# A change to a kernel

A Trainium2 kernel in Tile. Each change is traced through the code before it is run; then its result is given, and at the end why.

## The inputs

From the reference program:

~~~python
kernel_name = 'mk_gps_d2_gnn_r16_9b443a'
~~~

The reference program's inputs, by name, type and shape:

~~~text
x: float32 [625, 1024]
src: int32 [10000]
dst: int32 [10000]
L0_gnn_rms_w: float32 [1024]
L0_gnn_W_down: float32 [1024, 256]
L0_gnn_Wl: float32 [256, 256]
L0_gnn_Wr: float32 [256, 256]
L0_gnn_att: float32 [4, 64]
L0_gnn_W_up: float32 [256, 1024]
L0_mix_W_q: float32 [1024, 1024]
L0_mix_b_q: float32 [1024]
L0_mix_W_k: float32 [1024, 1024]
L0_mix_b_k: float32 [1024]
L0_mix_W_v: float32 [1024, 1024]
L0_mix_b_v: float32 [1024]
L0_mix_W_o: float32 [1024, 1024]
L0_mix_b_o: float32 [1024]
L0_ffn_w_gate: float32 [256, 1024]
L0_ffn_w_up: float32 [256, 1024]
L0_ffn_w_down: float32 [1024, 256]
L1_gnn_W_self0: float32 [1024, 1024]
L1_gnn_W_neigh0: float32 [1024, 1024]
L1_gnn_b0: float32 [1024]
L1_gnn_W_self1: float32 [1024, 1024]
L1_gnn_W_neigh1: float32 [1024, 1024]
L1_gnn_b1: float32 [1024]
L1_mix_Wq: float32 [1024, 1024]
L1_mix_bq: float32 [1024]
L1_mix_Wk: float32 [1024, 1024]
L1_mix_bk: float32 [1024]
L1_mix_Wv: float32 [1024, 1024]
L1_mix_bv: float32 [1024]
L1_mix_Wo: float32 [1024, 1024]
L1_mix_bo: float32 [1024]
L1_ffn_g1: float32 [1024]
L1_ffn_g2: float32 [1024]
L1_ffn_Wq: float32 [1024, 1024]
L1_ffn_Wkc: float32 [256, 1024]
L1_ffn_Wvc: float32 [256, 1024]
L1_ffn_Wo: float32 [1024, 1024]
L1_ffn_Wr: float32 [8, 1024]
L1_ffn_expert_bias: float32 [8]
L1_ffn_sW1: float32 [1024, 1024]
L1_ffn_sW2: float32 [1024, 1024]
L1_ffn_sW3: float32 [1024, 1024]
L1_ffn_eW1: float32 [8, 1024, 1024]
L1_ffn_eW2: float32 [8, 1024, 1024]
L1_ffn_eW3: float32 [8, 1024, 1024]
~~~

## The kernel

This version passes the check below.

~~~python
from contextlib import ExitStack
import concourse.bass as bass
import concourse.tile as tile
from concourse import mybir
from concourse.masks import make_identity
from concourse._compat import with_exitstack
FP = mybir.dt.float32
BF = mybir.dt.bfloat16
HF = mybir.dt.float16
I32 = mybir.dt.int32
AF = mybir.ActivationFunctionType
ALU = mybir.AluOpType
AX = mybir.AxisListType
PSUM = bass.MemoryType.PSUM
DRAM = bass.MemoryType.DRAM
N = 625
NT = 5
P = 125
NP = 626
HN = 313
E = 10000
ET = E // P
D = 1024
KC = D // 128
NE = 8
MAGIC = 12582912.0
FAR = -1.0e30
@with_exitstack
def gps_kernel(ctx: ExitStack, tc: tile.TileContext, w: dict, out: bass.AP):
    nc = tc.nc
    const = ctx.enter_context(tc.tile_pool(name="const", bufs=1))
    psum = ctx.enter_context(tc.tile_pool(name="psum", bufs=2, space=PSUM))
    dram = ctx.enter_context(tc.tile_pool(name="dram", bufs=1, space=DRAM))
    def ps1(name):
        return psum.tile([128, 512], FP, tag="ps1", name=name, bufs=2)
    def ps2(name):
        return psum.tile([128, 2, 512], FP, tag="ps2", name=name, bufs=3)
    x = const.tile([P, NT, D], FP, name="x")
    nc.sync.dma_start(out=x, in_=w["x"].rearrange("(t p) d -> p t d", p=P))
    ident = const.tile([128, 128], FP, name="ident")
    make_identity(nc, ident)
    eps_ln = const.tile([128, 1], FP, name="eps_ln")
    nc.vector.memset(eps_ln, 1e-5)
    eps_6 = const.tile([128, 1], FP, name="eps_6")
    nc.vector.memset(eps_6, 1e-6)
    blockmask = const.tile([128, 128], FP, name="blockmask")
    nc.vector.memset(blockmask, 0.0)
    nc.vector.memset(blockmask[0:64, 0:64], 1.0)
    nc.vector.memset(blockmask[64:128, 64:128], 1.0)
    turn = [0]
    def copy(dst, src):
        turn[0] ^= 1
        if turn[0]:
            nc.vector.tensor_copy(dst, src)
        else:
            nc.scalar.activation(dst, src, AF.Copy)
    def rows(pool, src, lo, n, tag, bufs=2):
        t = pool.tile([P, n], FP, tag=tag, name=tag, bufs=bufs)
        nc.sync.dma_start(out=t, in_=src[:, lo:lo + n].to_broadcast([P, n]))
        return t
    class Half:
        def __init__(self, pool, src, c):
            v = src.rearrange("(k p) n -> p k n", p=128)
            self.parts = []
            for i in range(2):
                t = pool.tile([128, 4, 512], FP, tag="w", name="w")
                nc.sync.dma_start(out=t, in_=v[:, 4 * i:4 * i + 4, c * 512:(c + 1) * 512])
                self.parts.append(t)
        def __call__(self, k, lo=0, n=512):
            return self.parts[k // 4][:, k % 4, lo:lo + n]
    def group(dst, pairs):
        for i, (lhsT, rhs) in enumerate(pairs):
            nc.tensor.matmul(dst, lhsT=lhsT, rhs=rhs, start=(i == 0), stop=(i == len(pairs) - 1))
    def feat(name, pairs):
        p = ps2(name)
        for h in range(2):
            group(p[:, h, :HN], [(a, b[:, h * HN:(h + 1) * HN]) for a, b in pairs])
        return p[:, :, :HN]
    def halves(ap):
        return ap.rearrange("p (h n) -> p h n", h=2)
    def nodes(t):
        return slice(t * P, (t + 1) * P)
    def pad(T):
        nc.vector.memset(T[:, :, N:NP], 0.0)
    def transpose_in(T, t, src, finish=None):
        for h in range(2):
            p = ps1("ptr").rearrange("p (c n) -> p c n", c=4)
            for c in range(4):
                k = 4 * h + c
                nc.tensor.transpose(p[:, c, :P], src[:, k * 128:(k + 1) * 128], ident[:P, :P])
            dst = T[:, 4 * h:4 * h + 4, nodes(t)]
            if finish is None:
                copy(dst, p[:, :, :P])
            else:
                finish(dst, p[:, :, :P], h)
    def norm_stats(pool):
        mv = pool.tile([P, NT, 2], FP, name="mv")
        for t in range(NT):
            st = pool.tile([P, 2, 6], FP, tag="st", name="st", bufs=2)
            for h in range(2):
                nc.vector.bn_stats(st[:, h, :], x[:, t, h * 512:(h + 1) * 512])
            nc.vector.bn_aggr(mv[:, t, :], st)
        rstd = pool.tile([P, NT], FP, name="rstd")
        nc.scalar.activation(rstd, mv[:, :, 1], AF.Sqrt, bias=eps_ln[:P], scale=1.0)
        nc.vector.reciprocal(rstd, rstd)
        return mv, rstd
    def normed(dst, t, stats):
        mv, rstd = stats
        nc.vector.tensor_scalar(dst, x[:, t, :], mv[:, t, 0:1], rstd[:, t:t + 1],
                                op0=ALU.subtract, op1=ALU.mult)
    def rms(dst, src, scratch):
        nc.scalar.activation(scratch, src, AF.Square, accum_out=dst)
        nc.scalar.activation(dst, dst, AF.Sqrt, bias=eps_6[:P], scale=1.0 / D)
        nc.vector.reciprocal(dst, dst)
    def linear_attention(pool, wpool, mid, xnT, oT, Wq, bq, Wk, bk, Wv, bv):
        bq_t = pool.tile([128, KC], FP, name="bq_t")
        nc.sync.dma_start(out=bq_t, in_=bq)
        for c in range(2):
            wk, wv = Half(wpool, Wk, c), Half(wpool, Wv, c)
            bk_t = rows(pool, bk, c * 512, 512, "bk_t")
            bv_t = rows(pool, bv, c * 512, 512, "bv_t")
            kf = mid([P, NT, 512], "kf")
            v = mid([P, NT, 4, 129], "v")
            nc.vector.memset(v[:, :, :, 128:129], 1.0)
            for t in range(NT):
                pk = ps1("pk")
                group(pk[:P], [(xnT[:, k, nodes(t)], wk(k)) for k in range(KC)])
                kb = pool.tile([P, 512], FP, tag="kb", name="kb", bufs=2)
                nc.vector.tensor_tensor(kb, pk[:P], bk_t, op=ALU.add)
                ke = pool.tile([P, 512], FP, tag="ke", name="ke", bufs=2)
                nc.scalar.activation(ke, kb, AF.Exp)
                nc.scalar.activation(kb, kb, AF.Relu)
                nc.vector.scalar_tensor_tensor(kf[:, t, :], ke, 1.0, kb, op0=ALU.min, op1=ALU.add)
                pv = ps1("pv")
                group(pv[:P], [(xnT[:, k, nodes(t)], wv(k)) for k in range(KC)])
                nc.vector.tensor_tensor(v[:, t, :, 0:128],
                                        pv[:P].rearrange("p (a b) -> p a b", a=4),
                                        bv_t.rearrange("p (a b) -> p a b", a=4), op=ALU.add)
            kv = pool.tile([128, 4, 256], FP, tag="kv", name="kv", bufs=1)
            for a in range(4):
                pkv = ps1("pkv")
                group(pkv[:, :129], [(kf[:, t, a * 128:(a + 1) * 128], v[:, t, a, :])
                                     for t in range(NT)])
                nc.vector.tensor_tensor(kv[:, a, 0:128], pkv[:, 0:128], blockmask, op=ALU.mult)
                ks = pool.tile([128, 1], FP, tag="ks", name="ks", bufs=2)
                nc.vector.tensor_copy(ks, pkv[:, 128:129])
                nc.vector.tensor_scalar(kv[:, a, 128:256], blockmask, ks, None, op0=ALU.mult)
            wq = Half(wpool, Wq, c)
            for a in range(4):
                m = 4 * c + a
                pq = feat("pq", [(wq(k, a * 128, 128), xnT[:, k, :]) for k in range(KC)])
                qe = pool.tile([128, NP], FP, tag="qe", name="qe", bufs=2)
                nc.scalar.activation(halves(qe), pq, AF.Exp, bias=bq_t[:, m:m + 1])
                qf = pool.tile([128, NP], FP, tag="qf", name="qf", bufs=2)
                nc.scalar.activation(halves(qf), pq, AF.Relu, bias=bq_t[:, m:m + 1])
                nc.vector.scalar_tensor_tensor(qf, qe, 1.0, qf, op0=ALU.min, op1=ALU.add)
                pd = feat("pd", [(kv[:, a, 128:256], qf)])
                z = pool.tile([128, NP], FP, tag="qe", name="z", bufs=2)
                nc.vector.tensor_scalar(halves(z), pd, 1e-6, None, op0=ALU.add)
                nc.vector.reciprocal(z, z)
                po = feat("po", [(kv[:, a, 0:128], qf)])
                nc.vector.tensor_tensor(halves(oT[:, m, :]), po, halves(z), op=ALU.mult)
    graph = ctx.enter_context(ExitStack())
    gpool = graph.enter_context(tc.tile_pool(name="graph", bufs=1))
    CT = gpool.tile([P, NT, NP], FP, name="CT")
    with ExitStack() as st0:
        pool = st0.enter_context(tc.tile_pool(name="l0", bufs=1))
        wpool = st0.enter_context(tc.tile_pool(name="l0w", bufs=4))
        big = st0.enter_context(tc.tile_pool(name="l0b", bufs=2))
        midp = st0.enter_context(tc.tile_pool(name="l0m", bufs=3))
        def mid(shape, name):
            return midp.tile(shape, FP, tag="mid", name=name)
        si = pool.tile([P, ET], I32, name="si")
        di = pool.tile([P, ET], I32, name="di")
        nc.scalar.dma_start(out=si, in_=w["src"])
        nc.scalar.dma_start(out=di, in_=w["dst"])
        sf = pool.tile([P, ET], FP, name="sf")
        df = pool.tile([P, ET], FP, name="df")
        nc.vector.tensor_copy(sf, si)
        nc.vector.tensor_copy(df, di)
        at = pool.tile([P, ET + NT], I32, name="at")
        nc.vector.scalar_tensor_tensor(at[:, :ET], df, float(N), sf, op0=ALU.mult, op1=ALU.add)
        ids = pool.tile([P, NT], FP, name="ids")
        nc.gpsimd.iota(ids, pattern=[[P, NT]], base=0, channel_multiplier=1,
                       allow_small_or_imprecise_dtypes=True)
        nc.vector.tensor_scalar(at[:, ET:], ids, float(N + 1), None, op0=ALU.mult)
        places = pool.tile([P, NP], HF, name="places")
        nc.gpsimd.iota(places, pattern=[[1, NP]], base=0, channel_multiplier=0,
                       allow_small_or_imprecise_dtypes=True)
        scores = dram.tile([N * N, 4], FP, name="scores")
        far = mid([P, 4 * N], "far")
        nc.gpsimd.memset(far, FAR)
        sview = scores.rearrange("(t p s) h -> t p (s h)", t=NT, p=P)
        for t in range(NT):
            nc.scalar.dma_start(out=sview[t], in_=far)
        stats = norm_stats(pool)
        xnT = big.tile([128, KC, NP], FP, tag="big", name="xnT")
        pad(xnT)
        r0 = pool.tile([P, NT], FP, name="r0")
        for t in range(NT):
            xn = midp.tile([P, 2, D], FP, tag="mid", name="xn")
            normed(xn[:, 0, :], t, stats)
            rms(r0[:, t:t + 1], xn[:, 0, :], xn[:, 1, :])
            transpose_in(xnT, t, xn[:, 0, :])
        wd = wpool.tile([128, KC, 256], FP, tag="w", name="wd")
        nc.sync.dma_start(out=wd, in_=w["W_down"].rearrange("(k p) n -> p k n", p=128))
        rw = pool.tile([128, KC], FP, name="rw")
        nc.sync.dma_start(out=rw, in_=w["rms_w"])
        nc.vector.tensor_tensor(wd, wd, rw.unsqueeze(2).to_broadcast([128, KC, 256]), op=ALU.mult)
        wlr = wpool.tile([128, 2, 512], FP, tag="w", name="wlr")
        nc.sync.dma_start(out=wlr[:, :, 0:256], in_=w["gat_Wl"].rearrange("(k p) n -> p k n", p=128))
        nc.sync.dma_start(out=wlr[:, :, 256:512], in_=w["gat_Wr"].rearrange("(k p) n -> p k n", p=128))
        att = pool.tile([P, 256], FP, name="att")
        nc.sync.dma_start(out=att, in_=w["att"].to_broadcast([P, 256]))
        xlr = mid([P, NT, 512], "xlr")
        xl1 = pool.tile([P, NT, 4, 65], FP, name="xl1")
        nc.vector.memset(xl1[:, :, :, 64:65], 1.0)
        xl_d = dram.tile([N, 256], FP, name="xl_d")
        xr_d = dram.tile([N, 256], FP, name="xr_d")
        for t in range(NT):
            pd = ps1("pxd")
            group(pd[:P, :256], [(xnT[:, k, nodes(t)], wd[:, k, :]) for k in range(KC)])
            xd = pool.tile([P, 256], FP, tag="xd", name="xd", bufs=2)
            nc.vector.tensor_scalar(xd, pd[:P, :256], r0[:, t:t + 1], None, op0=ALU.mult)
            pt = ps1("pxdT").rearrange("p (c n) -> p c n", c=4)
            for c in range(2):
                nc.tensor.transpose(pt[:, c, :P], xd[:, c * 128:(c + 1) * 128], ident[:P, :P])
            xdT = pool.tile([128, 2, P], FP, tag="xdT", name="xdT", bufs=2)
            copy(xdT, pt[:, 0:2, :P])
            pl = ps1("plr")
            group(pl[:P], [(xdT[:, k, :], wlr[:, k, :]) for k in range(2)])
            copy(xlr[:, t, :], pl[:P])
            nc.vector.tensor_copy(xl1[:, t, :, 0:64],
                                  xlr[:, t, 0:256].rearrange("p (h e) -> p h e", h=4))
        nc.scalar.dma_start(out=xl_d.rearrange("(t p) e -> p t e", p=P), in_=xlr[:, :, 0:256])
        nc.scalar.dma_start(out=xr_d.rearrange("(t p) e -> p t e", p=P), in_=xlr[:, :, 256:512])
        es = pool.tile([P, ET + NT, 4], FP, name="es")
        def score(m, lo, n):
            nc.vector.scalar_tensor_tensor(m, m, 0.2, m, op0=ALU.mult, op1=ALU.max)
            nc.vector.tensor_tensor(m, m, att.unsqueeze(1).to_broadcast([P, n, 256]), op=ALU.mult)
            nc.vector.tensor_reduce(es[:, lo:lo + n, :], m.rearrange("p t (h e) -> p t h e", h=4),
                                    AX.X, ALU.add)
            for t in range(lo, lo + n):
                nc.gpsimd.indirect_dma_start(
                    out=scores[:, :], out_offset=bass.IndirectOffsetOnAxis(ap=at[:, t:t + 1], axis=0),
                    in_=es[:, t, :], in_offset=None)
        G = 4
        for g in range(0, ET, G):
            a = pool.tile([P, G, 256], FP, tag="ga", name="ga", bufs=2)
            b = pool.tile([P, G, 256], FP, tag="gb", name="gb", bufs=2)
            for j in range(G):
                nc.gpsimd.indirect_dma_start(
                    out=a[:, j, :], out_offset=None, in_=xl_d[:, :],
                    in_offset=bass.IndirectOffsetOnAxis(ap=si[:, g + j:g + j + 1], axis=0))
                nc.gpsimd.indirect_dma_start(
                    out=b[:, j, :], out_offset=None, in_=xr_d[:, :],
                    in_offset=bass.IndirectOffsetOnAxis(ap=di[:, g + j:g + j + 1], axis=0))
            nc.vector.tensor_tensor(a, a, b, op=ALU.add)
            score(a, g, G)
        for t in range(NT):
            m = pool.tile([P, 1, 256], FP, tag="xd", name="gs", bufs=2)
            nc.vector.tensor_tensor(m[:, 0, :], xlr[:, t, 0:256], xlr[:, t, 256:512], op=ALU.add)
            score(m, ET + t, 1)
        for lo in range(0, NT, 2):
            n = min(2, NT - lo)
            pc = [ps2("pct") for _ in range(n)]
            for t in range(ET):
                od = pool.tile([P, NP], BF, tag="od", name="od", bufs=2)
                nc.vector.tensor_scalar(od, places, df[:, t:t + 1], None, op0=ALU.is_equal)
                os = pool.tile([P, 2 * P], BF, tag="os", name="os", bufs=2)
                nc.vector.tensor_scalar(os[:, :n * P], places[:, lo * P:(lo + n) * P],
                                        sf[:, t:t + 1], None, op0=ALU.is_equal)
                for j in range(n):
                    for h in range(2):
                        nc.tensor.matmul(pc[j][:P, h, :HN], lhsT=os[:, nodes(j)],
                                         rhs=od[:, h * HN:(h + 1) * HN],
                                         start=(t == 0), stop=(t == ET - 1))
            for j in range(n):
                copy(halves(CT[:, lo + j, :]), pc[j][:P, :, :HN])
        for t in range(NT):
            nc.vector.tensor_tensor(CT[:, t, nodes(t)], CT[:, t, nodes(t)], ident[:P, :P], op=ALU.add)
        oT = big.tile([128, KC, NP], FP, tag="big", name="oT")
        linear_attention(pool, wpool, mid, xnT, oT, w["L0_Wq"], w["L0_bq"], w["L0_Wk"], w["L0_bk"],
                         w["L0_Wv"], w["L0_bv"])
        goT = pool.tile([128, 2, N], FP, name="goT")
        for t in range(NT):
            sc = mid([P, N, 4], "sc")
            nc.scalar.dma_start(out=sc.rearrange("p s h -> p (s h)"), in_=sview[t])
            mx = pool.tile([P, 4], FP, tag="mx", name="mx", bufs=2)
            nc.vector.tensor_reduce(mx, sc.rearrange("p s h -> p h s"), AX.X, ALU.max)
            nc.vector.tensor_scalar(mx, mx, -1.0, None, op0=ALU.mult)
            ex = mid([P, 4, N], "ex")
            for h in range(4):
                nc.scalar.activation(ex[:, h, :], sc[:, :, h], AF.Exp, bias=mx[:, h:h + 1], scale=1.0)
            pT = mid([P, NT, 4, P], "pT")
            for s in range(NT):
                pp = ps1("pexT").rearrange("p (h n) -> p h n", h=4)
                for h in range(4):
                    nc.tensor.transpose(pp[:P, h, :P], ex[:, h, nodes(s)], ident[:P, :P])
                nc.vector.tensor_tensor(pT[:, s], pp[:P, :, :P],
                                        CT[:, s, nodes(t)].unsqueeze(1).to_broadcast([P, 4, P]),
                                        op=ALU.mult)
            pg = ps1("pg")
            pg4 = pg[:, :260].rearrange("p (h e) -> p h e", h=4)
            for h in range(4):
                group(pg4[:P, h, :], [(pT[:, s, h, :], xl1[:, s, h, :]) for s in range(NT)])
            den = pool.tile([P, 4], FP, tag="den", name="den", bufs=2)
            nc.vector.tensor_scalar(den, pg4[:P, :, 64], 1e-16, None, op0=ALU.add)
            nc.vector.reciprocal(den, den)
            go = pool.tile([P, 4, 64], FP, tag="go", name="go", bufs=2)
            nc.vector.tensor_tensor(go, pg4[:P, :, 0:64],
                                    den.unsqueeze(2).to_broadcast([P, 4, 64]), op=ALU.mult)
            pt = ps1("pgoT").rearrange("p (c n) -> p c n", c=4)
            for c in range(2):
                nc.tensor.transpose(pt[:, c, :P], go.rearrange("p h e -> p (h e)")[:, c * 128:(c + 1) * 128],
                                    ident[:P, :P])
            copy(goT[:, :, nodes(t)], pt[:, 0:2, :P])
        for c in range(2):
            bo_t = rows(pool, w["L0_bo"], c * 512, 512, "bk_t")
            wo = Half(wpool, w["L0_Wo"], c)
            wu = wpool.tile([128, 2, 512], FP, tag="w", name="wu")
            nc.sync.dma_start(out=wu, in_=w["W_up"].rearrange("(k p) n -> p k n", p=128)[:, :, c * 512:(c + 1) * 512])
            for t in range(NT):
                xc = x[:, t, c * 512:(c + 1) * 512]
                nc.gpsimd.tensor_tensor(xc, xc, bo_t, op=ALU.add)
                pp = ps1("px1")
                group(pp[:P], [(oT[:, k, nodes(t)], wo(k)) for k in range(KC)]
                      + [(goT[:, k, nodes(t)], wu[:, k, :]) for k in range(2)])
                nc.vector.tensor_tensor(xc, pp[:P], xc, op=ALU.add)
    with ExitStack() as st1:
        pool = st1.enter_context(tc.tile_pool(name="q0", bufs=1))
        wgu = pool.tile([128, KC, 512], FP, name="wgu")
        nc.sync.dma_start(out=wgu[:, :, 0:256], in_=w["w_gate"].rearrange("(k p) n -> p k n", p=128))
        nc.sync.dma_start(out=wgu[:, :, 256:512], in_=w["w_up"].rearrange("(k p) n -> p k n", p=128))
        wdn = pool.tile([128, 2, D], FP, name="wdn")
        nc.sync.dma_start(out=wdn, in_=w["w_down"].rearrange("(k p) n -> p k n", p=128))
        part = pool.tile([128, 3], FP, name="part")
        views = [wgu[:, :, 0:256], wgu[:, :, 256:512], wdn]
        for i, v in enumerate(views):
            nc.vector.tensor_reduce(part[:, i:i + 1], v, AX.XY, ALU.add, apply_absolute_value=True)
        mean1 = pool.tile([128, 128], FP, name="mean1")
        nc.vector.memset(mean1, 1.0 / (256 * D))
        pm = ps1("pm")
        group(pm[:, 0:3], [(mean1, part)])
        wmean = pool.tile([128, 3], FP, name="wmean")
        nc.vector.tensor_scalar(wmean, pm[:, 0:3], 1e-5, None, op0=ALU.max)
        wscale = pool.tile([128, 3], FP, name="wscale")
        nc.vector.reciprocal(wscale, wmean)
        for i, v in enumerate(views):
            nc.vector.tensor_scalar(v, v, wscale[:, i:i + 1], 1.0, op0=ALU.mult, op1=ALU.min)
            nc.vector.tensor_scalar(v, v, -1.0, MAGIC, op0=ALU.max, op1=ALU.add)
            nc.vector.tensor_scalar(v, v, MAGIC, None, op0=ALU.subtract)
        def quantise(dst, src, r, tag):
            nc.vector.tensor_reduce(r, src, AX.X, ALU.max, apply_absolute_value=True)
            nc.vector.tensor_scalar(r, r, 1e-5, None, op0=ALU.max)
            s = pool.tile([P, 1], FP, tag=tag, name=tag, bufs=2)
            nc.vector.reciprocal(s, r)
            nc.vector.tensor_scalar(s, s, 127.0, None, op0=ALU.mult)
            nc.vector.tensor_scalar(r, r, 1.0 / 127.0, None, op0=ALU.mult)
            nc.vector.tensor_scalar(dst, src, s, 127.0, op0=ALU.mult, op1=ALU.min)
            nc.vector.tensor_scalar(dst, dst, -128.0, MAGIC, op0=ALU.max, op1=ALU.add)
        def unmagic(dst, src, h=0):
            nc.vector.tensor_scalar(dst, src, MAGIC, None, op0=ALU.subtract)
        stats = norm_stats(pool)
        qT = pool.tile([128, KC, N], FP, name="qT")
        rx = pool.tile([P, NT], FP, name="rx")
        rh = pool.tile([P, NT], FP, name="rh")
        for t in range(NT):
            xn = pool.tile([P, D], FP, tag="xn", name="xn", bufs=2)
            normed(xn, t, stats)
            quantise(xn, xn, rx[:, t:t + 1], "sx")
            transpose_in(qT, t, xn, unmagic)
        for t in range(NT):
            pgu = ps1("pgu")
            group(pgu[:P], [(qT[:, k, nodes(t)], wgu[:, k, :]) for k in range(KC)])
            rgu = pool.tile([P, 2], FP, tag="rgu", name="rgu", bufs=2)
            nc.vector.tensor_scalar(rgu, wmean[:P, 0:2], rx[:, t:t + 1], None, op0=ALU.mult)
            sg = pool.tile([P, 256], FP, tag="sg", name="sg", bufs=2)
            nc.scalar.activation(sg, pgu[:P, 0:256], AF.Sigmoid, scale=rgu[:, 0:1])
            nc.vector.scalar_tensor_tensor(sg, pgu[:P, 0:256], rgu[:, 0:1], sg, op0=ALU.mult, op1=ALU.mult)
            nc.vector.scalar_tensor_tensor(sg, pgu[:P, 256:512], rgu[:, 1:2], sg, op0=ALU.mult, op1=ALU.mult)
            quantise(sg, sg, rh[:, t:t + 1], "sh")
            pt = ps1("phT").rearrange("p (c n) -> p c n", c=4)
            for c in range(2):
                nc.tensor.transpose(pt[:, c, :P], sg[:, c * 128:(c + 1) * 128], ident[:P, :P])
            hT = pool.tile([128, 2, P], FP, tag="hT", name="hT", bufs=2)
            unmagic(hT, pt[:, 0:2, :P])
            rd = pool.tile([P, 1], FP, tag="rd", name="rd", bufs=2)
            nc.vector.tensor_scalar(rd, wmean[:P, 2:3], rh[:, t:t + 1], None, op0=ALU.mult)
            for c in range(2):
                pp = ps1("pdn")
                group(pp[:P], [(hT[:, k, :], wdn[:, k, c * 512:(c + 1) * 512]) for k in range(2)])
                xc = x[:, t, c * 512:(c + 1) * 512]
                nc.vector.scalar_tensor_tensor(xc, pp[:P], rd, xc, op0=ALU.mult, op1=ALU.add)
    with ExitStack() as st2:
        pool = st2.enter_context(tc.tile_pool(name="l1", bufs=1))
        wpool = st2.enter_context(tc.tile_pool(name="l1w", bufs=4))
        big = st2.enter_context(tc.tile_pool(name="l1b", bufs=4))
        midp = st2.enter_context(tc.tile_pool(name="l1m", bufs=2))
        def mid(shape, name):
            return midp.tile(shape, FP, tag="mid", name=name)
        def bigT(name):
            return big.tile([128, KC, NP], FP, tag="big", name=name)
        ones = pool.tile([P, P], FP, name="ones")
        nc.vector.memset(ones, 1.0)
        for t in range(NT):
            nc.vector.tensor_tensor(CT[:, t, nodes(t)], CT[:, t, nodes(t)], ident[:P, :P], op=ALU.subtract)
        pdeg = ps2("pdeg")
        for h in range(2):
            group(pdeg[:P, h, :HN], [(ones, CT[:, s, h * HN:(h + 1) * HN]) for s in range(NT)])
        dinv = pool.tile([P, NP], FP, name="dinv")
        nc.vector.tensor_scalar(halves(dinv), pdeg[:P, :, :HN], 1.0, None, op0=ALU.max)
        nc.vector.reciprocal(dinv, dinv)
        for s in range(NT):
            nc.vector.tensor_tensor(CT[:, s, :], CT[:, s, :], dinv, op=ALU.mult)
        b0_t = pool.tile([128, KC], FP, name="b0_t")
        nc.sync.dma_start(out=b0_t, in_=w["b0"])
        stats = norm_stats(pool)
        xn = big.tile([P, NT, D], FP, tag="big", name="xn", padded_shape=[P, NT, D])
        xnT = bigT("xnT")
        pad(xnT)
        for t in range(NT):
            normed(xn[:, t, :], t, stats)
            transpose_in(xnT, t, xn[:, t, :])
        meanT = bigT("meanT")
        for k in range(KC):
            pa = feat("pa", [(xn[:, s, k * 128:(k + 1) * 128], CT[:, s, :]) for s in range(NT)])
            copy(halves(meanT[:, k, :]), pa)
        hT = bigT("hT")
        for c in range(2):
            ws, wn = Half(wpool, w["W_self0"], c), Half(wpool, w["W_neigh0"], c)
            for a in range(4):
                m = 4 * c + a
                ph = feat("ph", [(ws(k, a * 128, 128), xnT[:, k, :]) for k in range(KC)]
                          + [(wn(k, a * 128, 128), meanT[:, k, :]) for k in range(KC)])
                nc.scalar.activation(halves(hT[:, m, :]), ph, AF.Relu, bias=b0_t[:, m:m + 1])
        z = big.tile([P, NT, D], FP, tag="big", name="z")
        for c in range(2):
            wn = Half(wpool, w["W_neigh1"], c)
            for t in range(NT):
                pz = ps1("pz")
                group(pz[:P], [(hT[:, k, nodes(t)], wn(k)) for k in range(KC)])
                copy(z[:, t, c * 512:(c + 1) * 512], pz[:P])
        oT = bigT("oT")
        linear_attention(pool, wpool, mid, xnT, oT, w["L1_Wq"], w["L1_bq"], w["L1_Wk"], w["L1_bk"],
                         w["L1_Wv"], w["L1_bv"])
        for c in range(2):
            b1_t = rows(pool, w["b1"], c * 512, 512, "b1_t", bufs=1)
            bo_t = rows(pool, w["L1_bo"], c * 512, 512, "bo_t", bufs=1)
            nc.vector.tensor_tensor(b1_t, b1_t, bo_t, op=ALU.add)
            ws, wo = Half(wpool, w["W_self1"], c), Half(wpool, w["L1_Wo"], c)
            for t in range(NT):
                xc = x[:, t, c * 512:(c + 1) * 512]
                nc.gpsimd.tensor_tensor(xc, xc, b1_t, op=ALU.add)
                pp = ps1("px3")
                group(pp[:P], [(hT[:, k, nodes(t)], ws(k)) for k in range(KC)]
                      + [(oT[:, k, nodes(t)], wo(k)) for k in range(KC)]
                      + [(CT[:, s, nodes(t)], z[:, s, c * 512:(c + 1) * 512]) for s in range(NT)])
                nc.vector.tensor_tensor(xc, pp[:P], xc, op=ALU.add)
    graph.close()
    pool = ctx.enter_context(tc.tile_pool(name="moe", bufs=1))
    wpool = ctx.enter_context(tc.tile_pool(name="moew", bufs=9))
    big = ctx.enter_context(tc.tile_pool(name="moeb", bufs=3))
    def bigT(name):
        return big.tile([128, KC, NP], FP, tag="big", name=name)
    g_t = pool.tile([128, 2, KC], FP, name="g_t")
    nc.sync.dma_start(out=g_t[:, 0, :], in_=w["g1"])
    nc.sync.dma_start(out=g_t[:, 1, :], in_=w["g2"])
    eb_t = pool.tile([P, NE], FP, name="eb_t")
    nc.sync.dma_start(out=eb_t, in_=w["expert_bias"].to_broadcast([P, NE]))
    wr = pool.tile([128, KC, NE], FP, name="wr")
    nc.sync.dma_start(out=wr, in_=w["Wr"].rearrange("(k p) n -> p k n", p=128))
    def rms_T(T, X, r, which):
        pad(T)
        for t in range(NT):
            xs = pool.tile([P, D], FP, tag="xs", name="xs", bufs=2)
            rms(r[:, t:t + 1], X[:, t, :], xs)
            xs = pool.tile([P, D], FP, tag="xs", name="xs", bufs=2)
            nc.vector.tensor_scalar(xs, X[:, t, :], r[:, t:t + 1], None, op0=ALU.mult)
            def gain(dst, src, h):
                g = g_t[:, which, 4 * h:4 * h + 4].unsqueeze(2).to_broadcast([128, 4, P])
                nc.vector.tensor_tensor(dst, src, g, op=ALU.mult)
            transpose_in(T, t, xs, gain)
    stats = norm_stats(pool)
    X = big.tile([P, NT, D], FP, tag="big", name="X")
    for t in range(NT):
        normed(X[:, t, :], t, stats)
    r1 = pool.tile([P, NT], FP, name="r1")
    nxT = bigT("nxT")
    rms_T(nxT, X, r1, 0)
    kcT = pool.tile([128, 2, NP], FP, name="kcT")
    vc = pool.tile([P, NT, 256], FP, name="vc")
    wkc = wpool.tile([128, KC, 256], FP, tag="w", name="wkc")
    nc.sync.dma_start(out=wkc, in_=w["Wkc"].rearrange("(k p) n -> p k n", p=128))
    wvc = wpool.tile([128, KC, 256], FP, tag="w", name="wvc")
    nc.sync.dma_start(out=wvc, in_=w["Wvc"].rearrange("(k p) n -> p k n", p=128))
    for a in range(2):
        pk = feat("pkc", [(wkc[:, k, a * 128:(a + 1) * 128], nxT[:, k, :]) for k in range(KC)])
        copy(halves(kcT[:, a, :]), pk)
    for t in range(NT):
        pv = ps1("pvc")
        group(pv[:P, :256], [(nxT[:, k, nodes(t)], wvc[:, k, :]) for k in range(KC)])
        copy(vc[:, t, :], pv[:P, :256])
    aT = bigT("aT")
    for c in range(2):
        wq = Half(wpool, w["Wq"], c)
        for hh in range(2):
            head = 2 * c + hh
            qT = pool.tile([128, 2, NP], FP, tag="qT", name="qT", bufs=2)
            for a in range(2):
                pq = feat("pq", [(wq(k, (2 * hh + a) * 128, 128), nxT[:, k, :]) for k in range(KC)])
                copy(halves(qT[:, a, :]), pq)
            pT = pool.tile([P, NT, NP], FP, tag="pT", name="pT", bufs=1)
            pad(pT)
            for t in range(NT):
                psc = ps2("psc").rearrange("p h n -> p (h n)")
                for lo, hi in ((0, 512), (512, N)):
                    group(psc[:P, lo:hi], [(qT[:, a, nodes(t)], kcT[:, a, lo:hi]) for a in range(2)])
                mx = pool.tile([P, 1], FP, tag="mx", name="mx", bufs=2)
                nc.vector.tensor_reduce(mx, psc[:P, :N], AX.X, ALU.max)
                nc.vector.tensor_scalar(mx, mx, -1.0 / 16.0, None, op0=ALU.mult)
                pr = pool.tile([P, N], FP, tag="pr", name="pr", bufs=2)
                den = pool.tile([P, 1], FP, tag="den", name="den", bufs=2)
                nc.scalar.activation(pr, psc[:P, :N], AF.Exp, bias=mx, scale=1.0 / 16.0, accum_out=den)
                nc.vector.reciprocal(den, den)
                nc.vector.tensor_scalar(pr, pr, den, None, op0=ALU.mult)
                pp = ps2("ppT").rearrange("p h (c n) -> p (h c) n", c=4)
                for s in range(NT):
                    nc.tensor.transpose(pp[:P, s, :P], pr[:, nodes(s)], ident[:P, :P])
                copy(pT[:, :, nodes(t)], pp[:P, 0:NT, :P])
            for a in range(2):
                po = feat("po", [(vc[:, s, a * 128:(a + 1) * 128], pT[:, s, :]) for s in range(NT)])
                copy(halves(aT[:, 2 * head + a, :]), po)
    for c in range(2):
        wo = Half(wpool, w["Wo"], c)
        for t in range(NT):
            pp = ps1("pX2")
            group(pp[:P], [(aT[:, k, nodes(t)], wo(k)) for k in range(KC)])
            xc = X[:, t, c * 512:(c + 1) * 512]
            nc.vector.tensor_tensor(xc, pp[:P], xc, op=ALU.add)
    r2 = pool.tile([P, NT], FP, name="r2")
    tT = bigT("tT")
    rms_T(tT, X, r2, 1)
    nc.gpsimd.tensor_tensor(x, x, X, op=ALU.add)
    lg = pool.tile([P, NT, NE], FP, name="lg")
    for t in range(NT):
        pl = ps1("plg")
        group(pl[:P, :NE], [(tT[:, k, nodes(t)], wr[:, k, :]) for k in range(KC)])
        nc.vector.tensor_tensor(lg[:, t, :], pl[:P, :NE], eb_t, op=ALU.add)
    def wide(v):
        return v.unsqueeze(2).to_broadcast([P, NT, NE])
    def small(name):
        return pool.tile([P, NT], FP, name=name)
    m0 = small("m0")
    nc.vector.tensor_reduce(m0, lg, AX.X, ALU.max)
    nc.vector.tensor_tensor(lg, lg, wide(m0), op=ALU.subtract)
    nc.scalar.activation(lg, lg, AF.Exp)
    nc.vector.tensor_reduce(m0, lg, AX.X, ALU.add)
    nc.vector.reciprocal(m0, m0)
    nc.vector.tensor_tensor(lg, lg, wide(m0), op=ALU.mult)
    num = pool.tile([P, NT, NE], FP, name="num")
    nc.gpsimd.iota(num, pattern=[[0, NT], [1, NE]], base=-99, channel_multiplier=0,
                   allow_small_or_imprecise_dtypes=True)
    best, hots = [], []
    for i in range(2):
        m = small(f"best{i}")
        nc.vector.tensor_reduce(m, lg, AX.X, ALU.max)
        hot = pool.tile([P, NT, NE], FP, name=f"hot{i}")
        nc.vector.tensor_tensor(hot, lg, wide(m), op=ALU.is_equal)
        nc.vector.tensor_tensor(hot, hot, num, op=ALU.mult)
        first = small(f"first{i}")
        nc.vector.tensor_reduce(first, hot, AX.X, ALU.min)
        nc.vector.tensor_tensor(hot, num, wide(first), op=ALU.is_equal)
        if i == 0:
            nc.vector.scalar_tensor_tensor(lg, hot, -2.0, lg, op0=ALU.mult, op1=ALU.add)
        best.append(m)
        hots.append(hot)
    e2, p1 = small("e2"), small("p1")
    nc.vector.tensor_tensor(e2, best[1], best[0], op=ALU.subtract)
    nc.scalar.activation(e2, e2, AF.Exp)
    nc.vector.tensor_scalar(p1, e2, 1.0, None, op0=ALU.add)
    nc.vector.reciprocal(p1, p1)
    nc.vector.tensor_tensor(e2, e2, p1, op=ALU.mult)
    comb = pool.tile([P, NT, NE], FP, name="comb")
    nc.vector.tensor_tensor(comb, hots[0], wide(p1), op=ALU.mult)
    nc.vector.tensor_tensor(hots[1], hots[1], wide(e2), op=ALU.mult)
    nc.vector.tensor_tensor(comb, comb, hots[1], op=ALU.add)
    for e in range(-1, NE):
        W1, W3, W2 = (w["s" + k] if e < 0 else w["e" + k][e] for k in ("W1", "W3", "W2"))
        hT = bigT("hT")
        for c in range(2):
            w1, w3 = Half(wpool, W1, c), Half(wpool, W3, c)
            for a in range(4):
                p1_ = feat("p1", [(w1(k, a * 128, 128), tT[:, k, :]) for k in range(KC)])
                p3_ = feat("p3", [(w3(k, a * 128, 128), tT[:, k, :]) for k in range(KC)])
                sg = pool.tile([128, 2, HN], FP, tag="sg", name="sg", bufs=2)
                nc.scalar.activation(sg, p1_, AF.Sigmoid)
                nc.vector.tensor_tensor(sg, p1_, sg, op=ALU.mult)
                nc.vector.tensor_tensor(halves(hT[:, 4 * c + a, :]), p3_, sg, op=ALU.mult)
        for c in range(2):
            w2 = Half(wpool, W2, c)
            for t in range(NT):
                pp = ps1("py")
                group(pp[:P], [(hT[:, k, nodes(t)], w2(k)) for k in range(KC)])
                xc = x[:, t, c * 512:(c + 1) * 512]
                if e < 0:
                    nc.vector.tensor_tensor(xc, pp[:P], xc, op=ALU.add)
                else:
                    nc.vector.scalar_tensor_tensor(xc, pp[:P], comb[:, t, e:e + 1], xc,
                                                   op0=ALU.mult, op1=ALU.add)
                if e == NE - 1:
                    nc.sync.dma_start(out=out[nodes(t), c * 512:(c + 1) * 512], in_=xc)
def _layout(i):
    import numpy as np
    def T(a):
        return np.swapaxes(a, -1, -2)
    def row(a):
        return a.reshape(1, -1)
    def col(a):
        return a.reshape(-1, 128).T
    return {
        "x": i["x"],
        "src": i["src"].reshape(P, ET),
        "dst": i["dst"].reshape(P, ET),
        "rms_w": col(i["L0_gnn_rms_w"]),
        "W_down": i["L0_gnn_W_down"],
        "gat_Wl": i["L0_gnn_Wl"],
        "gat_Wr": i["L0_gnn_Wr"],
        "att": row(i["L0_gnn_att"]),
        "W_up": i["L0_gnn_W_up"],
        "L0_Wq": i["L0_mix_W_q"],
        "L0_bq": col(i["L0_mix_b_q"]),
        "L0_Wk": i["L0_mix_W_k"],
        "L0_bk": row(i["L0_mix_b_k"]),
        "L0_Wv": i["L0_mix_W_v"],
        "L0_bv": row(i["L0_mix_b_v"]),
        "L0_Wo": i["L0_mix_W_o"],
        "L0_bo": row(i["L0_mix_b_o"]),
        "w_gate": T(i["L0_ffn_w_gate"]),
        "w_up": T(i["L0_ffn_w_up"]),
        "w_down": T(i["L0_ffn_w_down"]),
        "W_self0": i["L1_gnn_W_self0"],
        "W_neigh0": i["L1_gnn_W_neigh0"],
        "b0": col(i["L1_gnn_b0"]),
        "W_self1": i["L1_gnn_W_self1"],
        "W_neigh1": i["L1_gnn_W_neigh1"],
        "b1": row(i["L1_gnn_b1"]),
        "L1_Wq": T(i["L1_mix_Wq"]),
        "L1_bq": col(i["L1_mix_bq"]),
        "L1_Wk": T(i["L1_mix_Wk"]),
        "L1_bk": row(i["L1_mix_bk"]),
        "L1_Wv": T(i["L1_mix_Wv"]),
        "L1_bv": row(i["L1_mix_bv"]),
        "L1_Wo": T(i["L1_mix_Wo"]),
        "L1_bo": row(i["L1_mix_bo"]),
        "g1": col(i["L1_ffn_g1"]),
        "g2": col(i["L1_ffn_g2"]),
        "Wq": T(i["L1_ffn_Wq"]),
        "Wkc": T(i["L1_ffn_Wkc"]),
        "Wvc": T(i["L1_ffn_Wvc"]),
        "Wo": T(i["L1_ffn_Wo"]),
        "Wr": T(i["L1_ffn_Wr"]),
        "expert_bias": row(i["L1_ffn_expert_bias"]),
        "sW1": T(i["L1_ffn_sW1"]),
        "sW2": T(i["L1_ffn_sW2"]),
        "sW3": T(i["L1_ffn_sW3"]),
        "eW1": T(i["L1_ffn_eW1"]),
        "eW2": T(i["L1_ffn_eW2"]),
        "eW3": T(i["L1_ffn_eW3"]),
    }
def kernel(**inputs):
    import numpy as np
    import concourse.bacc as bacc
    from concourse.bass_utils import run_bass_kernel_spmd as run
    nc = bacc.Bacc("TRN2", target_bir_lowering=False, num_devices=1)
    arrays, args = {}, {}
    for name, a in _layout({k: np.asarray(v) for k, v in inputs.items()}).items():
        a = np.ascontiguousarray(a)
        arrays[f"in_{name}_dram"] = a
        args[name] = nc.dram_tensor(f"in_{name}_dram", a.shape, mybir.dt.from_np(a.dtype),
                                    kind="ExternalInput").ap()
    out = nc.dram_tensor("out_0_dram", (N, D), FP, kind="ExternalOutput").ap()
    with tile.TileContext(nc) as tc:
        gps_kernel(tc, args, out)
    r = run(nc, [arrays], core_ids=[0])
    return r.results[0]["out_0_dram"]
~~~

## The check

Each version is built for the chip and then run in the instruction-level simulator with its race detector on. The run must end, and the outputs must be finite and agree with the reference within bounds. A version can fail by a data race, a semaphore race, a deadlock, NaN or inf, wrong values, a read of memory that it has not written, or a refusal by the build. The simulator fills memory that was never written with NaN and refuses most reads of bytes that still belong to an earlier tile. Tile gives a tile its slot at its first write; tiles of one tag take their slots in the order in which the code first writes them, while other ready work may be reordered; a deadlock over slots is found when the kernel is built.

## Change 1, to the kernel above

~~~diff
--- before.py
+++ after.py
@@ -23,6 +23,8 @@
 D = 1024
 KC = D // 128
 NE = 8
+NB = 17
+NB_MIN = 10
 MAGIC = 12582912.0
 FAR = -1.0e30
 @with_exitstack
@@ -458,29 +460,33 @@
                       + [(CT[:, s, nodes(t)], z[:, s, c * 512:(c + 1) * 512]) for s in range(NT)])
                 nc.vector.tensor_tensor(xc, pp[:P], xc, op=ALU.add)
     graph.close()
-    pool = ctx.enter_context(tc.tile_pool(name="moe", bufs=1))
-    wpool = ctx.enter_context(tc.tile_pool(name="moew", bufs=9))
-    big = ctx.enter_context(tc.tile_pool(name="moeb", bufs=3))
+    wpool = ctx.enter_context(tc.tile_pool(name="moew", bufs=7))
+    keep = ctx.enter_context(tc.tile_pool(name="moek", bufs=1))
+    tT = keep.tile([128, KC, NP], FP, name="tT")
+    rows_d = dram.tile([N + 1, D], FP, name="rows_d")
+    slots_d = dram.tile([128 * NB, 1], I32, name="slots_d")
+    y_d = dram.tile([128 * NB, D], FP, name="y_d")
+    g_t = keep.tile([128, 2, KC], FP, name="g_t")
+    nc.sync.dma_start(out=g_t[:, 0, :], in_=w["g1"])
+    nc.sync.dma_start(out=g_t[:, 1, :], in_=w["g2"])
+    def by_gain(dst, src, which, h, n):
+        g = g_t[:, which, 4 * h:4 * h + 4].unsqueeze(2).to_broadcast([128, 4, n])
+        nc.vector.tensor_tensor(dst, src, g, op=ALU.mult)
+    attn = ctx.enter_context(ExitStack())
+    pool = attn.enter_context(tc.tile_pool(name="moe", bufs=1))
+    big = attn.enter_context(tc.tile_pool(name="moeb", bufs=3))
     def bigT(name):
         return big.tile([128, KC, NP], FP, tag="big", name=name)
-    g_t = pool.tile([128, 2, KC], FP, name="g_t")
-    nc.sync.dma_start(out=g_t[:, 0, :], in_=w["g1"])
-    nc.sync.dma_start(out=g_t[:, 1, :], in_=w["g2"])
-    eb_t = pool.tile([P, NE], FP, name="eb_t")
-    nc.sync.dma_start(out=eb_t, in_=w["expert_bias"].to_broadcast([P, NE]))
-    wr = pool.tile([128, KC, NE], FP, name="wr")
-    nc.sync.dma_start(out=wr, in_=w["Wr"].rearrange("(k p) n -> p k n", p=128))
-    def rms_T(T, X, r, which):
+    def rms_T(T, X, r, which, store=None):
         pad(T)
         for t in range(NT):
             xs = pool.tile([P, D], FP, tag="xs", name="xs", bufs=2)
             rms(r[:, t:t + 1], X[:, t, :], xs)
             xs = pool.tile([P, D], FP, tag="xs", name="xs", bufs=2)
             nc.vector.tensor_scalar(xs, X[:, t, :], r[:, t:t + 1], None, op0=ALU.mult)
-            def gain(dst, src, h):
-                g = g_t[:, which, 4 * h:4 * h + 4].unsqueeze(2).to_broadcast([128, 4, P])
-                nc.vector.tensor_tensor(dst, src, g, op=ALU.mult)
-            transpose_in(T, t, xs, gain)
+            if store is not None:
+                nc.scalar.dma_start(out=store[nodes(t), :], in_=xs)
+            transpose_in(T, t, xs, lambda dst, src, h: by_gain(dst, src, which, h, P))
     stats = norm_stats(pool)
     X = big.tile([P, NT, D], FP, tag="big", name="X")
     for t in range(NT):
@@ -539,9 +545,18 @@
             xc = X[:, t, c * 512:(c + 1) * 512]
             nc.vector.tensor_tensor(xc, pp[:P], xc, op=ALU.add)
     r2 = pool.tile([P, NT], FP, name="r2")
-    tT = bigT("tT")
-    rms_T(tT, X, r2, 1)
+    zero = pool.tile([1, D], FP, name="zero")
+    nc.vector.memset(zero, 0.0)
+    nc.scalar.dma_start(out=rows_d[N:N + 1, :], in_=zero)
+    rms_T(tT, X, r2, 1, rows_d)
     nc.gpsimd.tensor_tensor(x, x, X, op=ALU.add)
+    attn.close()
+    pool = ctx.enter_context(tc.tile_pool(name="exp", bufs=1))
+    wpool2 = ctx.enter_context(tc.tile_pool(name="moew2", bufs=4))
+    eb_t = pool.tile([P, NE], FP, name="eb_t")
+    nc.sync.dma_start(out=eb_t, in_=w["expert_bias"].to_broadcast([P, NE]))
+    wr = pool.tile([128, KC, NE], FP, name="wr")
+    nc.sync.dma_start(out=wr, in_=w["Wr"].rearrange("(k p) n -> p k n", p=128))
     lg = pool.tile([P, NT, NE], FP, name="lg")
     for t in range(NT):
         pl = ps1("plg")
@@ -581,35 +596,144 @@
     nc.vector.tensor_scalar(p1, e2, 1.0, None, op0=ALU.add)
     nc.vector.reciprocal(p1, p1)
     nc.vector.tensor_tensor(e2, e2, p1, op=ALU.mult)
-    comb = pool.tile([P, NT, NE], FP, name="comb")
-    nc.vector.tensor_tensor(comb, hots[0], wide(p1), op=ALU.mult)
-    nc.vector.tensor_tensor(hots[1], hots[1], wide(e2), op=ALU.mult)
-    nc.vector.tensor_tensor(comb, comb, hots[1], op=ALU.add)
-    for e in range(-1, NE):
-        W1, W3, W2 = (w["s" + k] if e < 0 else w["e" + k][e] for k in ("W1", "W3", "W2"))
-        hT = bigT("hT")
+    before = pool.tile([P, P], FP, name="before")
+    nc.gpsimd.memset(before, 1.0)
+    nc.gpsimd.affine_select(out=before, in_=before, pattern=[[1, P]], compare_op=ALU.is_gt, fill=0.0,
+                            base=0, channel_multiplier=-1)
+    ones = pool.tile([P, P], FP, name="ones")
+    nc.vector.memset(ones, 1.0)
+    both = pool.tile([P, NT, NE], FP, name="both")
+    nc.vector.tensor_tensor(both, hots[0], hots[1], op=ALU.add)
+    prank = ps1("prank")
+    flat = both.rearrange("p t e -> p (t e)")
+    group(prank[:P, 0:NT * NE], [(before, flat)])
+    rank = pool.tile([P, NT + 1, NE], FP, name="rank")
+    nc.vector.tensor_copy(rank[:, 0:NT, :], prank[:P, 0:NT * NE].rearrange("p (t e) -> p t e", t=NT))
+    ptot = ps1("ptot")
+    group(ptot[:P, 0:NT * NE], [(ones, flat)])
+    upto = pool.tile([P, NT + 1, NE], FP, name="upto")
+    nc.vector.memset(upto[:, 0, :], 0.0)
+    for t in range(NT):
+        nc.vector.tensor_tensor(upto[:, t + 1, :], upto[:, t, :], ptot[:P, t * NE:(t + 1) * NE], op=ALU.add)
+    nblk = pool.tile([P, NE], I32, name="nblk")
+    nc.vector.tensor_scalar(nblk, upto[:, NT, :], 127.0, None, op0=ALU.add)
+    nc.vector.tensor_scalar(nblk, nblk, 7, None, op0=ALU.arith_shift_right)
+    ends = [pool.tile([P, NE], FP, name=f"ends{i}") for i in range(4)]
+    nc.vector.tensor_copy(ends[0], nblk)
+    first_blk = pool.tile([P, NE], FP, name="first_blk")
+    for i in range(3):
+        d = 1 << i
+        nc.vector.tensor_copy(ends[i + 1][:, 0:d], ends[i][:, 0:d])
+        nc.vector.tensor_tensor(ends[i + 1][:, d:NE], ends[i][:, d:NE], ends[i][:, 0:NE - d], op=ALU.add)
+    nc.vector.tensor_tensor(first_blk, ends[3], ends[0], op=ALU.subtract)
+    nc.vector.tensor_scalar(first_blk, first_blk, 128.0, None, op0=ALU.mult)
+    rank = rank[:, 0:NT, :]
+    nc.vector.tensor_tensor(rank, rank, upto[:, 0:NT, :], op=ALU.add)
+    nc.vector.tensor_tensor(rank, rank, first_blk.unsqueeze(1).to_broadcast([P, NT, NE]), op=ALU.add)
+    place_f = pool.tile([P, 2, NT], FP, name="place_f")
+    for i in range(2):
+        nc.vector.tensor_tensor(hots[i], hots[i], rank, op=ALU.mult)
+        nc.vector.tensor_reduce(place_f[:, i, :], hots[i], AX.X, ALU.add)
+    place = pool.tile([P, 2, NT], I32, name="place")
+    nc.vector.tensor_copy(place, place_f)
+    at_b = pool.tile([P, 2, NT], I32, name="at_b")
+    nc.vector.tensor_scalar(at_b, place, 7, None, op0=ALU.arith_shift_right)
+    at_p = pool.tile([P, 2, NT], I32, name="at_p")
+    nc.vector.tensor_scalar(at_p, place, 127, None, op0=ALU.bitwise_and)
+    at_s = pool.tile([P, 2, NT], I32, name="at_s")
+    nc.vector.scalar_tensor_tensor(at_s, at_p, float(NB), at_b, op0=ALU.mult, op1=ALU.add)
+    token = pool.tile([P, NT], I32, name="token")
+    nc.gpsimd.iota(token, pattern=[[P, NT]], base=0, channel_multiplier=1)
+    none = pool.tile([128, NB], I32, name="none")
+    nc.gpsimd.memset(none, N)
+    slots_v = slots_d.rearrange("(p b) o -> p (b o)", b=NB)
+    nc.scalar.dma_start(out=slots_v, in_=none)
+    for i in range(2):
+        for t in range(NT):
+            nc.gpsimd.indirect_dma_start(
+                out=slots_d[:, :], out_offset=bass.IndirectOffsetOnAxis(ap=at_s[:, i, t:t + 1], axis=0),
+                in_=token[:, t:t + 1], in_offset=None)
+    slots = pool.tile([128, NB], I32, name="slots")
+    nc.scalar.dma_start(out=slots, in_=slots_v)
+    blk = pool.tile([P, NB, NE], FP, name="blk")
+    nc.gpsimd.iota(blk, pattern=[[1, NB], [0, NE]], base=0, channel_multiplier=0,
+                   allow_small_or_imprecise_dtypes=True)
+    nc.vector.tensor_tensor(blk, blk, ends[3].unsqueeze(1).to_broadcast([P, NB, NE]), op=ALU.is_ge)
+    exp_f = pool.tile([P, NB], FP, name="exp_f")
+    nc.vector.tensor_reduce(exp_f, blk, AX.X, ALU.add)
+    meta = pool.tile([P, NB + 1], I32, name="meta")
+    nc.vector.tensor_scalar(meta[:, 0:NB], exp_f, float(NE - 1), None, op0=ALU.min)
+    nc.vector.tensor_copy(meta[:, NB:NB + 1], ends[3][:, NE - 1:NE])
+    count = nc.values_load(meta[0:1, NB:NB + 1], min_val=0, max_val=NB,
+                           skip_runtime_bounds_check_because="a sum of eight clamped counts of blocks")
+    hT = pool.tile([128, KC, NP], FP, name="hT")
+    for c in range(2):
+        w1, w3 = Half(wpool, w["sW1"], c), Half(wpool, w["sW3"], c)
+        for a in range(4):
+            p1_ = feat("p1", [(w1(k, a * 128, 128), tT[:, k, :]) for k in range(KC)])
+            p3_ = feat("p3", [(w3(k, a * 128, 128), tT[:, k, :]) for k in range(KC)])
+            sg = pool.tile([128, 2, HN], FP, tag="sg", name="sg", bufs=2)
+            nc.scalar.activation(sg, p1_, AF.Sigmoid)
+            nc.vector.tensor_tensor(sg, p1_, sg, op=ALU.mult)
+            nc.vector.tensor_tensor(halves(hT[:, 4 * c + a, :]), p3_, sg, op=ALU.mult)
+    def block(b):
+        e = nc.values_load(meta[0:1, b:b + 1], engines=(mybir.EngineType.SP,), min_val=0, max_val=NE - 1,
+                           skip_runtime_bounds_check_because="clamped to the experts' range on the chip")
+        W1, W3, W2 = (w["e" + k][bass.ds(e, 1)].rearrange("o a b -> (o a) b") for k in ("W1", "W3", "W2"))
+        xg = pool.tile([128, D], FP, tag="xg", name="xg", bufs=3)
+        nc.gpsimd.indirect_dma_start(out=xg, out_offset=None, in_=rows_d[:, :],
+                                     in_offset=bass.IndirectOffsetOnAxis(ap=slots[:, b:b + 1], axis=0))
+        xgT = pool.tile([128, KC, 128], FP, tag="xgT", name="xgT", bufs=2)
+        for h in range(2):
+            p = ps1("pxg").rearrange("p (c n) -> p c n", c=4)
+            for c in range(4):
+                k = 4 * h + c
+                nc.tensor.transpose(p[:, c, :], xg[:, k * 128:(k + 1) * 128], ident)
+            by_gain(xgT[:, 4 * h:4 * h + 4, :], p, 1, h, 128)
+        hb = pool.tile([128, KC, 128], FP, tag="hb", name="hb", bufs=2)
         for c in range(2):
             w1, w3 = Half(wpool, W1, c), Half(wpool, W3, c)
+            pu = ps2("pu")
+            group(pu[:, 0, :], [(xgT[:, k, :], w1(k)) for k in range(KC)])
+            group(pu[:, 1, :], [(xgT[:, k, :], w3(k)) for k in range(KC)])
+            su = pool.tile([128, 512], FP, tag="su", name="su", bufs=2)
+            nc.scalar.activation(su, pu[:, 0, :], AF.Sigmoid)
+            nc.vector.tensor_tensor(su, pu[:, 0, :], su, op=ALU.mult)
+            nc.vector.tensor_tensor(su, pu[:, 1, :], su, op=ALU.mult)
+            p = ps1("phb").rearrange("p (c n) -> p c n", c=4)
             for a in range(4):
-                p1_ = feat("p1", [(w1(k, a * 128, 128), tT[:, k, :]) for k in range(KC)])
-                p3_ = feat("p3", [(w3(k, a * 128, 128), tT[:, k, :]) for k in range(KC)])
-                sg = pool.tile([128, 2, HN], FP, tag="sg", name="sg", bufs=2)
-                nc.scalar.activation(sg, p1_, AF.Sigmoid)
-                nc.vector.tensor_tensor(sg, p1_, sg, op=ALU.mult)
-                nc.vector.tensor_tensor(halves(hT[:, 4 * c + a, :]), p3_, sg, op=ALU.mult)
+                nc.tensor.transpose(p[:, a, :], su[:, a * 128:(a + 1) * 128], ident)
+            copy(hb[:, 4 * c:4 * c + 4, :], p)
+        yb = pool.tile([128, D], FP, tag="yb", name="yb", bufs=2)
+        py = ps2("pyb")
         for c in range(2):
-            w2 = Half(wpool, W2, c)
-            for t in range(NT):
-                pp = ps1("py")
-                group(pp[:P], [(hT[:, k, nodes(t)], w2(k)) for k in range(KC)])
-                xc = x[:, t, c * 512:(c + 1) * 512]
-                if e < 0:
-                    nc.vector.tensor_tensor(xc, pp[:P], xc, op=ALU.add)
-                else:
-                    nc.vector.scalar_tensor_tensor(xc, pp[:P], comb[:, t, e:e + 1], xc,
-                                                   op0=ALU.mult, op1=ALU.add)
-                if e == NE - 1:
-                    nc.sync.dma_start(out=out[nodes(t), c * 512:(c + 1) * 512], in_=xc)
+            w2 = Half(wpool2, W2, c)
+            group(py[:, c, :], [(hb[:, k, :], w2(k)) for k in range(KC)])
+            copy(yb[:, c * 512:(c + 1) * 512], py[:, c, :])
+        nc.scalar.dma_start(out=y_d[b * 128:(b + 1) * 128, :], in_=yb)
+    for b in range(NB_MIN):
+        block(b)
+    w2s = [Half(wpool2, w["sW2"], c) for c in range(2)]
+    def rest(b):
+        with tc.If(count > b):
+            block(b)
+            if b + 1 < NB:
+                rest(b + 1)
+    rest(NB_MIN)
+    for t in range(NT):
+        for i, weight in enumerate((p1, e2)):
+            yg = pool.tile([P, D], FP, tag="xg", name="yg", bufs=3)
+            nc.gpsimd.indirect_dma_start(out=yg, out_offset=None, in_=y_d[:, :],
+                                         in_offset=bass.IndirectOffsetOnAxis(ap=place[:, i, t:t + 1], axis=0))
+            nc.vector.scalar_tensor_tensor(x[:, t, :], yg, weight[:, t:t + 1], x[:, t, :],
+                                           op0=ALU.mult, op1=ALU.add)
+    for t in range(NT):
+        for c in range(2):
+            pp = ps1("py")
+            group(pp[:P], [(hT[:, k, nodes(t)], w2s[c](k)) for k in range(KC)])
+            xc = x[:, t, c * 512:(c + 1) * 512]
+            nc.vector.tensor_tensor(xc, pp[:P], xc, op=ALU.add)
+        nc.sync.dma_start(out=out[nodes(t), :], in_=x[:, t, :])
 def _layout(i):
     import numpy as np
     def T(a):
~~~

### Trace

1. The diff, hunk by hunk.
- Constants: `NB = 17`, `NB_MIN = 10`.
- Pools: `moew` goes from 9 to 7 slots. `moek` holds `tT` and `g_t`. DRAM tiles `rows_d` [626, 1024], `slots_d` [2176, 1] and `y_d` [2176, 1024] are added. `moe` and `moeb` move under `attn`.
- `rms_T` gains `store`, and the gain is applied by `by_gain`.
- `zero` fills row 625 of `rows_d`. `attn.close()` follows, then `exp` and `moew2` (4 slots, tag "w") are opened.
- Routing: `before`, `ones`, `rank`, `upto`, `nblk`, `ends`, `place`, `at_s`, `slots`, `blk`, `meta`, register `count`.
- The shared expert's up half writes `hT`. `block(b)` handles 128 gathered rows.
- Ten plain blocks, then `w2s`, then seven nested `tc.If`, then gathers of `y_d`, then the shared expert's down half and the store.

2. Are 17 and 10 the right bounds? There are 2·625 = 1250 assignments. At least ceil(1250/128) = 10 blocks are needed. At most floor((1250 + 8·127)/128) = floor(2266/128) = 17. Both constants match.

3. Is the ranking right? `affine_select` keeps 1 where j − p > 0, so `before[p, j]` is 1 for p < j. With it as `lhsT`, output row j is the sum over p < j, an exclusive rank. `upto[:, t]` adds the totals of earlier tiles: t = 0 gives 0, and index 5 gives the full count. `ends` scans with d = 1, 2, 4 over eight experts and is inclusive. `first_blk` = (ends[3] − ends[0])·128. A count of 0 gives (0+127)>>7 = 0 blocks; 128 gives 1; 129 gives 2. All values are small integers, exact in fp32.

4. Do the two layouts agree? Place q has b = q>>7 and p = q&127, and `at_s` = 17p + b. `slots_v` reads `(p b)` with b = 17, so `slots[p, b]` holds the token of place 128b + p. Block b stores rows 128b to 128b+127 of `y_d`, and the final gather uses `place`. The largest index is 127·17 + 16 = 2175, inside 2176 rows.

5. Is unwritten memory gathered? Empty slots hold N = 625, which `zero` fills; rows 0 to 624 come from `store[nodes(t), :]`. Every assigned place lies in a block below `count`, so its `y_d` row is written. `blk >= ends[3]` counts finished experts, clamped to 7. This closes on those lines.

6. Space in the attention phase is near the limit, so bytes are added, rounded to 32. const: 20480 + 512 + 512 + 64 = 21568. moew: 57344. moek: 20032 + 64 = 20096. moeb: 3·20480 = 61440. moe: xs 8192, small statistics 256, kcT 5024, vc 5120, qT 10048, pT 12544, pr 5056, mx and den 128, r2 32, zero 4096, giving 50496. The total is 210944. The Trainium skill's SBUF page gives about 208 KiB usable, 212992 bytes. It fits with about 1,900 left.

7. Space in the expert phase: const 21568, moew 57344, moew2 32768 and moek 20096 make 131776. `exp` has hT 20032, sg 5056, xg 12288, xgT 8192, hb 8192, su 4096 and yb 8192, 66048 in all, plus about 4.2 KB of small tiles. The total is near 202000, which fits.

8. PSUM: tag ps1 has 2 single banks and ps2 has 3 tiles of 2 banks, 8 in all, unchanged. In `block`, the two groups of `pu` use separate halves, hence separate banks. [128, 512] is one bank. Legal.

9. Slots of `moew2`, plain blocks. `w2 = Half(wpool2, W2, c)` writes two tiles of 8 KiB, so a block takes four tiles for c = 0 and 1. Their readers are the `py` groups in the same block, which then free them. Blocks 0 to 9 rotate through four slots without trouble.

10. Then comes `w2s = [Half(wpool2, w["sW2"], c) for c in range(2)]`. Two Halves of two parts are four tiles of tag "w" in `moew2`, first written by their DMAs. That is 4 of 4 slots. Who reads them? Only `group(pp[:P], [(hT[:, k, nodes(t)], w2s[c](k)) ...])` in the last loop, after `rest(NB_MIN)`.

11. What do the conditional blocks need? `rest(10)` opens `tc.If(count > b)` and calls `block(10)`, whose `w2 = Half(wpool2, W2, c)` asks for a fifth tile of that tag. It is first written after the four of `w2s`, by code order. The slot is free only once a `w2s` tile has had its last read. For every part that is at t = 4 of the last loop: part 0 is read with k = 0..3 and part 1 with k = 4..7 for all five t.

12. Could those last matmuls be scheduled ahead of the Ifs, since `hT` and `w2s` are ready? The `py` tiles share tag ps1 with `pxg` and `phb` inside the Ifs and are first written after them, which already forbids it. Suppose it did not. ps1 has two slots, so the third `py` group needs the first one evacuated. The evacuation is `tensor_tensor(xc, pp[:P], xc)`, which follows `scalar_tensor_tensor(x[:, t, :], yg, ...)` on the same bytes. `yg` is gathered from `y_d[:, :]`, which the block in the If also writes. So at most two of ten groups could run, and t = 4 is never reached.

13. The cycle is: W2 load in block 10 → slot of `w2s` → matmul at t = 4 → PSUM evacuation → add of `yg` → store of `y_d` in block 10 → matmul with its W2. The runtime value of `count` does not matter, since slots are given when the kernel is built and the If body is always scheduled.

14. Remaining places. `moew` with 7 slots: a c step of `block` holds w1 and w3, four tiles, and is released in the block. xg has three slots, with `yg` sharing the shape width and released by its add. DMAs with the register `e` go out on SP, matching `engines=(SP,)`. The builder's handling of seven nested Ifs and their registers is not in the printed lines and is left open.

15. Weighing: routing arithmetic, layouts, space and banks close. The slots of `moew2` do not: four tiles are held across conditional blocks that need the same four slots, on every schedule. The forecast is a deadlock found when the kernel is built.

Verdict before the run: it deadlocks (chance of passing: 5 in 100).

### Result

The version deadlocked.

~~~text
DeadlockException: Deadlock detected!
Tile w_8953 (needed by I-8859, BassTileConditionalBlock from kernel.py::718) is waiting for a slot of tag 'w' (without tag= or offset=, a tile's tag is its name) of pool 'moew2' (bufs=4); all of that tag's slots are held by w_8851, w_8853, w_8855, w_8857.
If the tiles on a line above must be live at the same time, raise bufs= for their tag or give some of them another tag.
  line 807, in kernel: with tile.TileContext(nc) as tc:
~~~

## Trying a fix

Steps 10 to 13 found this fault. The four holders `w_8851`, `w_8853`, `w_8855` and `w_8857` are likely the parts of `w2s`, and `w_8953` the first `W2` part inside the conditional block. Loading `w2s` after `rest(NB_MIN)` cures it without more slots.

~~~diff
--- before.py
+++ after.py
@@ -714,5 +714,4 @@
     for b in range(NB_MIN):
         block(b)
-    w2s = [Half(wpool2, w["sW2"], c) for c in range(2)]
     def rest(b):
         with tc.If(count > b):
@@ -721,4 +720,5 @@
                 rest(b + 1)
     rest(NB_MIN)
+    w2s = [Half(wpool2, w["sW2"], c) for c in range(2)]
     for t in range(NT):
         for i, weight in enumerate((p1, e2)):
~~~

Every tile of `moew2` written before `w2s` now has its last reader in its own block, so the conditional blocks find free slots. The four parts of `w2s` come last and nothing later asks for that tag. No space is added, and the other pools are as in steps 6 to 8. The remaining risk is a second fault behind this one, in the seven nested `tc.If` or the register-indexed loads that step 14 left open. Chance of passing: 85 in 100.

The patched version passed the check.

The run confirms that the build finds a slot for each request in `moew2` and that the outputs agree in the simulator; the patched version was not run on a chip. The patch cures the fault. It gives up the load of `sW2` ahead of the conditional blocks. The printed code shows no other place to mend. The run does not show how many conditional blocks were taken.

## Why change 1 failed

The deciding rule is stated with the check: a tile gets its slot at its first write, and tiles of one tag are first written in code order. Tiles held until after a later request of the same tag therefore count in full against `bufs`. Before the change, every weight `Half` of the experts, shared or routed, was read within its own pass of the loop over `c`, so its slots came free without waiting for a later pass.

On a chip. The build stops while the instructions are being ordered, so no program exists and nothing reaches a chip.

The trace in hindsight. The forecast was right. Steps 10 and 11 decided it, and step 12 shut the way out through the `py` groups. The recounts agree: 210944 bytes in the attention phase, about 202000 in the expert phase, blocks between 10 and 17. Step 14 left the seven nested Ifs open; the patched version keeps them and passes, so that doubt is settled for the build and, for the inputs of the check, in the simulator. Step 5 argued that no unwritten row of `y_d` is gathered. The failing build never ran, but the patched version leaves `y_d` to the blocks alone and passes, which agrees with step 5 for the inputs of the check.

To carry over. When a change preloads tiles from a rotating pool ahead of code that draws on the same tag, count the slots held until a last read that must come after that code, add the slots that this code needs, and compare with `bufs`.
